# A change to a kernel

A Trainium2 kernel in Tile for eight cores. Each change is traced through the code before it is run; then its result is given, and at the end why.

## The inputs

From the reference program:

~~~python
kernel_name = 'mk_seq_postln_d1_jaxref_r8_1cb8d7'
~~~

The reference program's inputs, by name, type and shape, before any split over the cores:

~~~text
L0_attn_hidden_states: bfloat16 [4, 256, 256]
L0_attn_ln_w: bfloat16 [256]
L0_attn_ln_b: bfloat16 [256]
L0_attn_W_in: bfloat16 [256, 1288]
L0_attn_dt_bias: bfloat16 [8]
L0_attn_A_log: bfloat16 [8]
L0_attn_D: bfloat16 [8]
L0_attn_norm_w: bfloat16 [512]
L0_attn_W_out: bfloat16 [512, 256]
L0_attn_fc1_w: bfloat16 [256, 1024]
L0_attn_fc1_b: bfloat16 [1024]
L0_attn_fc2_w: bfloat16 [1024, 256]
L0_attn_fc2_b: bfloat16 [256]
L0_ffn_w_fc: bfloat16 [640, 256]
L0_ffn_w_proj: bfloat16 [256, 640]
~~~

## The kernel

This version passes the check below.

~~~python
import contextlib
import concourse.bass as bass
import concourse.tile as tile
from concourse import mybir
AF = mybir.ActivationFunctionType
OP = mybir.AluOpType
BF = mybir.dt.bfloat16
F32 = mybir.dt.float32
PSUM = bass.MemoryType.PSUM
EPS = 1e-5
def input_shard_spec():
    every = ("core_a", "core_b", "hbm")
    return {
        "L0_attn_hidden_states": (("core_a", "core_b"), None, None),
        "L0_ffn_w_fc": (every, None),
        "L0_ffn_w_proj": (every, None),
    }
def kernel(tc, ins, outs):
    nc = tc.nc
    x_in = ins["L0_attn_hidden_states"].ap()
    out = outs[0]
    V, S, G, T, Y = nc.vector, nc.scalar, nc.gpsimd, nc.tensor, nc.sync
    with contextlib.ExitStack() as st:
        sb = st.enter_context(tc.sbuf_pool(name="sb", bufs=1))
        ps = st.enter_context(tc.tile_pool(name="ps", bufs=1, space=PSUM))
        st.enter_context(tc.manual_schedule())
        def sbt(shape, dt, name):
            return sb.tile(shape, dt, name=name)
        def bank(n, name, dt=F32):
            return ps.tile([128, 512 if dt == F32 else 1024], dt, name=name, tag=f"b{n}")
        def mm(o, l, r, start=False, stop=False):
            T.matmul(o, l, r, start=start, stop=stop, skip_group_check=True)
        x2 = sbt([128, 2, 256], BF, "x2")
        W = sbt([128, 2, 776], BF, "W")
        Wz = sbt([128, 2, 512], BF, "Wz")
        F1 = sbt([128, 2, 1024], BF, "F1")
        Wo = sbt([128, 4, 256], BF, "Wo")
        F2 = sbt([128, 8, 256], BF, "F2")
        wfs = sbt([80, 256], BF, "wfs")
        wps = sbt([32, 640], BF, "wps")
        rows = sbt([128, 16], BF, "rows")
        lw = sbt([128, 128], BF, "lw")
        rowb = sbt([128, 8], BF, "rowb")
        lwb = sbt([128, 128], BF, "lwb")
        rowd = sbt([128, 256], BF, "rowd")
        w_in = ins["L0_attn_W_in"].ap().rearrange("(c p) n -> p c n", p=128)
        asum = sbt([128, 2], F32, "asum")
        asums = sbt([128, 8, 2, 2], F32, "asums")
        qf = sbt([128, 2, 8, 80], BF, "qf")
        qp = sbt([128, 8, 160], BF, "qp")
        every = sbt([128, 8, 256], BF, "every")
        V.memset(lw[:], 0.0)
        V.memset(lwb[:], 0.0)
        V.memset(rows[:], 0.0)
        V.memset(rowb[:], 0.0)
        V.memset(rowd[:], 0.0)
        Y.dma_start(out=x2[:], in_=x_in[0].rearrange("(h p) f -> p h f", p=128))
        S.dma_start(out=lw[0:2, :], in_=ins["L0_attn_ln_w"].ap().rearrange("(k p) -> k p", p=128))
        S.dma_start(out=lw[2:4, :], in_=ins["L0_attn_ln_b"].ap().rearrange("(k p) -> k p", p=128))
        S.preload_act_table_set("natural_log_exp_and_others")
        S.dma_start(out=lwb[0:4, :], in_=ins["L0_attn_norm_w"].ap().rearrange("(c p) -> c p", p=128))
        S.dma_start(out=lwb[4:12, :], in_=ins["L0_attn_fc1_b"].ap().rearrange("(k p) -> k p", p=128))
        Y.dma_start(out=wfs[:], in_=ins["L0_ffn_w_fc"].ap())
        Y.dma_start(out=W[:], in_=w_in[:, :, 512:1288])
        Y.dma_start(out=wps[:], in_=ins["L0_ffn_w_proj"].ap())
        Y.dma_start(out=Wz[:], in_=w_in[:, :, 0:512])
        Y.dma_start(out=F1[:], in_=ins["L0_attn_fc1_w"].ap().rearrange("(c p) n -> p c n", p=128))
        Y.dma_start(out=Wo[:], in_=ins["L0_attn_W_out"].ap().rearrange("(c p) n -> p c n", p=128))
        Y.dma_start(out=F2[:], in_=ins["L0_attn_fc2_w"].ap().rearrange("(c p) n -> p c n", p=128))
        onesb = sbt([128, 128], BF, "onesb")
        G.memset(onesb[:], 1.0)
        ident = sbt([128, 128], BF, "ident")
        G.affine_select(ident[:], onesb[:], pattern=[[-1, 128]], compare_op=OP.is_equal, fill=0.0,
                        base=0, channel_multiplier=1)
        G.dma_start(out=rows[0:1, 0:8], in_=ins["L0_attn_A_log"].ap().unsqueeze(0))
        G.dma_start(out=rows[0:1, 8:16], in_=ins["L0_attn_dt_bias"].ap().unsqueeze(0))
        tri = sbt([128, 128], BF, "tri")
        G.affine_select(tri[:], onesb[:], pattern=[[1, 128]], compare_op=OP.is_ge, fill=0.0,
                        base=0, channel_multiplier=-1)
        G.dma_start(out=rowb[0:1, 0:8], in_=ins["L0_attn_D"].ap().unsqueeze(0))
        G.dma_start(out=rowd[0:1, :], in_=ins["L0_attn_fc2_b"].ap().unsqueeze(0))
        half_g = G.partition_id() % 2
        cc = st.enter_context(tc.collective(replica_groups=[list(range(8))], sems=7,
                                            shared_outs=[asums[:], qf[:], qp[:], every[:]]))
        xown = sbt([128, 256], BF, "xown")
        G.tensor_copy(xown[:], x2[:, bass.ds(half_g, 1), :].rearrange("p a f -> p (a f)"))
        epst = sbt([128, 1], F32, "epst")
        V.memset(epst[:], EPS)
        tab = sbt([128, 2], F32, "tab")
        V.memset(tab[:, 0:1], 0.0)
        V.memset(tab[:, 1:2], 1.0)
        eps2 = sbt([128, 1], F32, "eps2")
        V.memset(eps2[:], 2048 * EPS)
        mhalf = sbt([128, 1], F32, "mhalf")
        V.memset(mhalf[:], -0.5)
        half_v = V.partition_id() % 2
        ident2 = sbt([128, 128], BF, "ident2")
        V.tensor_scalar(ident2[:], ident[:], 2.0, None, op0=OP.mult)
        maskn = sbt([128, 128], BF, "maskn")
        V.tensor_scalar(maskn[:], tri[:], 1.0, 30000.0, op0=OP.subtract, op1=OP.mult)
        stri = sbt([128, 128], BF, "stri")
        V.tensor_tensor(stri[:], onesb[:], tri[:], op=OP.subtract)
        sel0 = ident[:, 0:1].to_broadcast([128, 128])
        mask4 = maskn[:].unsqueeze(1).to_broadcast([128, 4, 128])
        sm = bank(0, "sm")
        seg = [bank(1 + g, f"seg{g}") for g in range(2)]
        pt = [bank(3, "ptp", BF), bank(4, "pto", BF)]
        wt = bank(5, "wt", BF)
        wb = bank(7, "wb")
        pm = bank(6, "pm")
        pA = pm[:, 256:264]
        def warm(n, b):
            for _ in range(n):
                mm(b[:], ident[:], onesb[:].unsqueeze(1).to_broadcast([128, 4, 128]), start=True, stop=True)
        warm(5, wb)
        mm(pA, sel0, rows[:, 0:8], start=True, stop=True)
        mm(seg[0][:], ident[:], mask4, start=True)
        mm(sm[:, 112:116], lw[:], ident[:, 0:4], start=True, stop=True)
        mm(seg[1][:], ident[:], mask4, start=True)
        st6 = [sbt([128, 6], F32, f"st6{t}") for t in range(2)]
        mv1 = [sbt([128, 2], F32, f"mv1{t}") for t in range(2)]
        rs1 = [sbt([128, 1], F32, f"rs1{t}") for t in range(2)]
        xn = [sbt([128, 256], BF, f"xn{t}") for t in range(2)]
        for t in range(2):
            V.bn_stats(st6[t][:], x2[:, t, :])
            V.bn_aggr(mv1[t][:], st6[t][:])
            S.activation(rs1[t][:], mv1[t][:, 1:2], AF.Ln, bias=epst[:])
            S.activation(rs1[t][:], rs1[t][:], AF.Exp, scale=-0.5)
        Apos = sbt([128, 8], F32, "Apos")
        S.activation(Apos[:], pA, AF.Exp)
        S.preload_act_table_set("softplus")
        wT = sbt([128, 320], BF, "wT")
        V.tensor_scalar(xn[0][:], x2[:, 0, :], mv1[0][:, 0:1], rs1[0][:], op0=OP.subtract, op1=OP.mult)
        lnf = sbt([128, 4], F32, "lnf")
        V.tensor_copy(lnf[:], sm[:, 112:116])
        halfm = sbt([128, 1], F32, "halfm")
        V.tensor_copy(halfm[:], tab[:, bass.ds(half_v, 1)])
        V.tensor_scalar(xn[1][:], x2[:, 1, :], mv1[1][:, 0:1], rs1[1][:], op0=OP.subtract, op1=OP.mult)
        for c in range(2):
            T.transpose(pt[0][:, c * 128:(c + 1) * 128], xn[0][:, c * 128:(c + 1) * 128], ident[:])
        for t in range(2):
            for c in range(2):
                T.transpose(pt[1][:, (t * 2 + c) * 128:(t * 2 + c + 1) * 128], xn[t][:, c * 128:(c + 1) * 128], ident[:])
        for c in range(2):
            T.transpose(wt[:, c * 80:(c + 1) * 80], wfs[:, c * 128:(c + 1) * 128], ident[0:80, 0:80])
        for c in range(5):
            T.transpose(wt[:, 160 + c * 32:192 + c * 32], wps[:, c * 128:(c + 1) * 128], ident[0:32, 0:32])
        mm(pm[:, 0:256], ident2[:], xown[:], start=True)
        pd = pm[:, 272:288]
        mm(sm[:, 48:56], sel0, rowb[:], start=True, stop=True)
        mm(pm[:, 0:256], sel0, rowd[:])
        mm(sm[:, 56:66], lwb[:], ident[:, 0:10], start=True, stop=True)
        cols = sbt([128, 18], F32, "cols")
        Db, nb = cols[:, 0:8], cols[:, 8:18]
        hso = sbt([128, 2, 128], BF, "hso")
        hsp = [sbt([128, 128], BF, f"hsp{c}") for c in range(2)]
        for c in range(2):
            V.tensor_scalar(hsp[c][:], pt[0][:, c * 128:(c + 1) * 128], lnf[:, c:c + 1], lnf[:, 2 + c:3 + c],
                            op0=OP.mult, op1=OP.add)
        S.activation(cols[:], sm[:, 48:66], AF.Copy)
        for c in range(2):
            V.tensor_scalar(hso[:, c, :], pt[1][:, bass.ds(half_v * 256 + c * 128, 128)], lnf[:, c:c + 1], lnf[:, 2 + c:3 + c],
                            op0=OP.mult, op1=OP.add)
        Wc = [sbt([128, 4, 2, 64], BF, f"Wc{c}") for c in range(2)]
        for c, eng in ((0, G), (1, G)):
            eng.tensor_copy(Wc[c][:].rearrange("p k g n -> p g k n"),
                            W[:, c, 256:768].rearrange("p (g k n) -> p g k n", g=2, k=4))
        V.tensor_copy(wT[:], wt[:, 0:320])
        V.tensor_reduce(asum[:], wt[:, 0:320].rearrange("p (w n) -> p w n", w=2), mybir.AxisListType.X, OP.add, apply_absolute_value=True)
        asp = sbt([128, 2, 2], BF, "asp")
        G.tensor_copy(asp[:, 0, :], asum[:])
        G.tensor_tensor(asp[:, 1, :], asum[:], asp[:, 0, :], op=OP.subtract)
        pxb = bank(4, "pxb")
        pxp = bank(3, "pxp")
        mm(pd[:, 0:16], sel0, rows[:, 8:16].unsqueeze(1).to_broadcast([128, 2, 8]))
        mm(pd[:, 0:8], hso[:, 0, :], W[:, 0, 768:776])
        mm(pd[:, 8:16], hsp[0][:], W[:, 0, 768:776])
        mm(pd[:, 8:16], hsp[1][:], W[:, 1, 768:776])
        mm(pd[:, 0:8], hso[:, 1, :], W[:, 1, 768:776], stop=True)
        for c in range(2):
            mm(pxb[:, 0:128], hso[:, c, :], W[:, c, 0:128], start=(c == 0))
        for c in range(2):
            mm(pxb[:, 128:256], W[:, c, 128:256], hso[:, c, :], stop=(c == 1))
        pc = bank(7, "pc")
        for k in range(4):
            for c in range(2):
                mm(pc[:, k * 128:(k + 1) * 128], Wc[c][:, k].rearrange("p g n -> p (g n)"), hso[:, c, :],
                   start=(k == 0 and c == 0), stop=(k == 3 and c == 1))
        for c in range(2):
            mm(pxp[:, 0:256], hsp[c][:], W[:, c, 0:256], start=(c == 0), stop=(c == 1))
        dt = sbt([128, 16], F32, "dt")
        S.activation(dt[:], pd[:, 0:16], AF.Softplus)
        S.preload_act_table_set("exp_and_others")
        dtA = sbt([128, 2, 8], BF, "dtA")
        V.scalar_tensor_tensor(dtA[:], dt[:].rearrange("p (t h) -> p t h", t=2), -1.0,
                               Apos[:].unsqueeze(1).to_broadcast([128, 2, 8]), op0=OP.mult, op1=OP.mult)
        dtAn = sbt([128, 8], BF, "dtAn")
        V.tensor_tensor(dtAn[:], dt[:, 0:8], Apos[:], op=OP.mult)
        mm(sm[:, 72:80], stri[:], dtA[:, 1, :], start=True, stop=True)
        xbs = sbt([128, 512], BF, "xbs")
        V.tensor_copy(xbs[:, 256:512], pxb[:, 0:256])
        ew = sbt([128, 8], F32, "ew")
        xo = xbs[:, 256:384].rearrange("p (g q) -> p g q", g=2)
        xp = xbs[:, 0:128].rearrange("p (g q) -> p g q", g=2)
        CT = sbt([128, 4, 128], BF, "CT")
        for e in range(2):
            V.tensor_copy(CT[:, 2 * e:2 * e + 2, :], pc[:, e * 256:(e + 1) * 256].rearrange("p (k i) -> p k i", k=2))
        V.tensor_copy(xbs[:, 0:256], pxp[:, 0:256])
        S.activation(ew[:], sm[:, 72:80], AF.Exp)
        wp = sbt([128, 8], F32, "wp")
        V.scalar_tensor_tensor(wp[:], dt[:, 8:16], halfm[:], ew[:], op0=OP.mult, op1=OP.mult)
        for g in range(2):
            for k in range(4):
                h = g * 4 + k
                mm(seg[g][:, k * 128:(k + 1) * 128], dtA[:, 0, h:h + 1].to_broadcast([128, 128]), tri[:])
            mm(seg[g][:], tri[:], dtAn[:, g * 4:g * 4 + 4].unsqueeze(2).to_broadcast([128, 4, 128]), stop=True)
        def headmul(eng, dst, src, sc):
            eng.tensor_tensor(dst, src.unsqueeze(2).to_broadcast([128, 2, 4, 64]),
                              sc.rearrange("p (g k) -> p g k", g=2).unsqueeze(3).to_broadcast([128, 2, 4, 64]),
                              op=OP.mult)
        th = [sbt([128, 256], BF, f"th{g}") for g in range(2)]
        xdt = sbt([128, 2, 4, 64], BF, "xdt")
        headmul(G, xdt[:], xo, dt[:, 0:8])
        xw = sbt([128, 2, 4, 64], BF, "xw")
        headmul(G, xw[:], xp, wp[:])
        pg = [bank(4, "pg0"), bank(5, "pg1")]
        L = [sbt([128, 512], BF, f"L{g}") for g in range(2)]
        M = [sbt([128, 512], BF, f"M{g}") for g in range(2)]
        for g in range(2):
            mm(pg[g][:, 0:256], xbs[g * 64:(g + 1) * 64, 384:512], CT[g * 64:(g + 1) * 64, 0:2, :], start=True)
        for g in range(2):
            mm(pg[g][:, 256:512], xbs[g * 64:(g + 1) * 64, 384:512], CT[g * 64:(g + 1) * 64, 2:4, :], stop=True)
            S.activation(L[g][:], seg[g][:], AF.Exp)
        pE = bank(7, "pE")
        for k in range(4):
            for g in range(2):
                h = g * 4 + k
                mm(pE[g * 64:(g + 1) * 64, k * 128:(k + 1) * 128], dtA[:, 0, h:h + 1].to_broadcast([128, 64]), tri[:],
                   start=(k == 0), stop=(k == 3))
        mm(pm[:, 288:292], onesb[:], asp[:].rearrange("p a w -> p (a w)"))
        E = sbt([128, 4, 128], BF, "E")
        S.activation(E[:], pE[:].rearrange("p (k i) -> p k i", k=4), AF.Exp)
        V.tensor_tensor(M[0][:], pg[0][:], L[0][:], op=OP.mult)
        asl = sbt([128, 2, 2], F32, "asl")
        V.tensor_copy(asl[:], pm[:, 288:292].rearrange("p (a w) -> p a w", a=2))
        V.tensor_tensor(M[1][:], pg[1][:], L[1][:], op=OP.mult)
        inc = cc.remote_dma_broadcast_einops(asums[:], asl[:], remote_sem=cc.sems[0], repeat="R p a f -> S p R a f")
        cc.wait_inc(cc.sems[0], inc, acquire=[asums[:]])
        Dx = sbt([128, 2, 4, 64], BF, "Dx")
        headmul(G, Dx[:], xo, Db)
        Ce = sbt([128, 4, 128], BF, "Ce")
        V.tensor_tensor(Ce[:], CT[:], E[:], op=OP.mult)
        pz = [bank(3, "pz0")[:, 0:256], sm[:, 256:512]]
        h1 = sbt([128, 8, 128], BF, "h1")
        ph = [bank(1, "ph0"), bank(2, "ph1")]
        def fc1(n):
            b, k = n // 4, n % 4
            for c in range(2):
                mm(ph[b][:, k * 128:(k + 1) * 128], F1[:, c, n * 128:(n + 1) * 128], hso[:, c, :],
                   start=(n == 0 and c == 0), stop=(k == 3 and c == 1))
        for m in range(4):
            for c in range(2):
                mm(pz[m // 2][:, (m % 2) * 128:(m % 2 + 1) * 128], Wz[:, c, m * 128:(m + 1) * 128], hso[:, c, :],
                   start=(m % 2 == 0 and c == 0), stop=(m % 2 == 1 and c == 1))
        for g in range(2):
            S.activation(th[g][:], pz[g], AF.Tanh, scale=0.5)
        S.preload_act_table_set("gelu_apprx_tanh_and_others")
        for n in range(4):
            fc1(n)
        mm(ph[1][:, 256:512], lwb[:], ident[:, 10:12].unsqueeze(2).to_broadcast([128, 2, 128]), start=True)
        pS = bank(7, "pS")
        for g in range(2):
            mm(pS[g * 64:(g + 1) * 64, 0:256], xbs[:, 128 + g * 64:192 + g * 64], xw[:, g].rearrange("p k q -> p (k q)"),
               start=True, stop=True)
        py = [bank(4, "py0"), bank(5, "py1")]
        def yt(g, k):
            return py[g][(k % 2) * 64:(k % 2 + 1) * 64, (k // 2) * 128:(k // 2 + 1) * 128]
        for g in range(2):
            for k in range(4):
                mm(yt(g, k), xdt[:, g, k, :], M[g][:, k * 128:(k + 1) * 128], start=(k < 2))
        zs = sbt([128, 512], BF, "zs")
        gss = [slice(g * 256, (g + 1) * 256) for g in range(2)]
        def gate(g):
            V.scalar_tensor_tensor(zs[:, gss[g]], th[g][:], 1.0, pz[g], op0=OP.add, op1=OP.mult)
        gate(0)
        Sp = sbt([128, 4, 64], BF, "Sp")
        V.tensor_copy(Sp[:], pS[:, 0:256].rearrange("p (k q) -> p k q", k=4))
        asr = sbt([128, 2], F32, "asr")
        V.tensor_reduce(asr[:], asums[:].rearrange("p r a w -> p w r a"), mybir.AxisListType.XY, OP.add)
        N = 640 * 256
        thr = sbt([128, 2], F32, "thr")
        am = sbt([128, 2], F32, "am")
        ffs = sbt([128, 1], F32, "ffs")
        lt = [sbt([128, 160], BF, f"lt{w}") for w in range(2)]
        ql = [sbt([128, 160], BF, f"ql{w}") for w in range(2)]
        def below(w, eng):
            eng.tensor_scalar(lt[w][:], wT[:, w * 160:(w + 1) * 160], -1.0, thr[:, w:w + 1], op0=OP.mult, op1=OP.is_gt)
        def ternary(w):
            V.scalar_tensor_tensor(ql[w][:], wT[:, w * 160:(w + 1) * 160], thr[:, w:w + 1], lt[w][:], op0=OP.is_gt,
                                   op1=OP.subtract)
        for n in range(4):
            S.activation(h1[:, n, :], ph[0][:, n * 128:(n + 1) * 128], AF.Gelu_apprx_tanh, bias=nb[:, 4 + n:5 + n])
        gate(1)
        V.tensor_scalar(thr[:], asr[:], 0.7 / N, 0.7e-5, op0=OP.mult, op1=OP.max)
        fc1(4)
        for g in range(2):
            for m in range(2):
                mm(py[g][:, m * 128:(m + 1) * 128], Dx[:, g, 2 * m:2 * m + 2, :].rearrange("p k q -> p (k q)"), ident[:])
        for g in range(2):
            gs = slice(g * 64, (g + 1) * 64)
            for k in range(4):
                mm(yt(g, k), Sp[gs, k, :], Ce[gs, k, :], stop=(k >= 2))
        fc1(5)
        fc1(6)
        fc1(7)
        yg = [sbt([128, 2, 128], BF, f"yg{g}") for g in range(2)]
        y2 = [sbt([128, 2, 128], BF, f"y2{g}") for g in range(2)]
        sq = sbt([128, 256], BF, "sq")
        sst = sbt([128, 1], F32, "sst")
        def gated(g):
            V.tensor_tensor(yg[g][:], py[g][:, 0:256].rearrange("p (m i) -> p m i", m=2),
                            zs[:, g * 256:(g + 1) * 256].rearrange("p (m i) -> p m i", m=2), op=OP.mult)
        gated(0)
        below(0, V)
        gated(1)
        ternary(0)
        V.tensor_tensor(y2[1][:], yg[1][:], yg[1][:], op=OP.mult)
        for n in (4, 5):
            S.activation(h1[:, n, :], ph[1][:, (n - 4) * 128:(n - 3) * 128], AF.Gelu_apprx_tanh, bias=nb[:, 4 + n:5 + n])
        S.activation(h1[:, 6:8, :], ph[1][:, 256:512].rearrange("p (k i) -> p k i", k=2), AF.Gelu_apprx_tanh)
        def norm_w(c):
            G.tensor_scalar(Wo[:, c, :], Wo[:, c, :], nb[:, c:c + 1], 512.0 ** 0.5, op0=OP.mult, op1=OP.mult)
        for c in range(3):
            norm_w(c)
        G.tensor_tensor(y2[0][:], yg[0][:], yg[0][:], op=OP.mult)
        norm_w(3)
        pa = bank(3, "pa")
        def out_proj(c):
            mm(pa[:, 0:256], yg[c // 2][:, c % 2, :], Wo[:, c, :], start=(c == 0), stop=(c == 3))
        def fc2(n):
            mm(pm[:, 0:256], h1[:, n, :], F2[:, n, :], stop=(n == 7))
        fc2(0)
        fc2(1)
        out_proj(0)
        fc2(2)
        out_proj(1)
        fc2(3)
        fc2(4)
        pw = bank(7, "pw")
        for c in range(2):
            mm(pw[:, 0:80], onesb[:], ql[0][:, c * 80:(c + 1) * 80], start=(c == 0), stop=(c == 1))
        qc = sbt([128, 2, 80], BF, "qc")
        V.scalar_tensor_tensor(qc[:], pw[:, 0:80].unsqueeze(1).to_broadcast([128, 2, 80]), -1.0 / 256,
                               ql[0][:].rearrange("p (c n) -> p c n", c=2), op0=OP.mult, op1=OP.add)
        pq = bank(4, "pq")
        for c in range(4):
            mm(pq[:, 0:1], y2[c // 2][:, c % 2, :], onesb[:, 0:1], start=(c == 0), stop=(c == 3))
        S.activation(sst[:], pq[:, 0:1], AF.Identity, bias=eps2[:])
        out_proj(2)
        out_proj(3)
        fc2(5)
        fc2(6)
        fc2(7)
        below(1, V)
        ternary(1)
        inc = cc.remote_dma_broadcast_einops(qf[:], qc[:], remote_sem=cc.sems[1], repeat="R p c f -> S p c R f")
        cc.wait_inc(cc.sems[1], inc, acquire=[qf[:]])
        rms = sbt([128, 1], F32, "rms")
        G.tensor_tensor(rms[:], sst[:], mhalf[:], op=OP.pow)
        inc = cc.remote_dma_broadcast_einops(qp[:], ql[1][:], remote_sem=cc.sems[2], repeat="R p f -> S p R f")
        cc.wait_inc(cc.sems[2], inc, acquire=[qp[:]])
        G.tensor_scalar(am[:], asr[:], 1.0 / N, 1e-5, op0=OP.mult, op1=OP.max)
        G.tensor_scalar(ffs[:], am[:, 0:1], am[:, 0:1], 1.0, op0=OP.mult, op1=OP.mult)
        G.tensor_tensor(ffs[:], ffs[:], am[:, 1:2], op=OP.mult)
        pasb = sbt([128, 256], F32, "pasb")
        S.activation(pasb[:], pa[:, 0:256], AF.Copy)
        wb2 = bank(0, "wb2")
        warm(2, wb2)
        vb = sbt([128, 256], BF, "vb")
        v = sbt([128, 256], F32, "v")
        vs = sbt([128, 1], F32, "vs")
        V.scalar_tensor_tensor(vb[:], pasb[:], rms[:], pm[:, 0:256], op0=OP.mult, op1=OP.add, accum_out=vs[:])
        vm = sbt([128, 1], F32, "vm")
        G.tensor_scalar(vm[:], vs[:], -1.0 / 256, None, op0=OP.mult)
        px = [bank(1, "px0", BF), bank(4, "px1", BF)]
        vbT = [sbt([128, 128], BF, f"vbT{c}") for c in range(2)]
        for c in range(2):
            T.transpose(px[c][:, 0:128], vb[:, c * 128:(c + 1) * 128], ident[:])
            V.tensor_copy(vbT[c][:], px[c][:, 0:128])
        V.scalar_tensor_tensor(v[:], pasb[:], rms[:], pm[:, 0:256], op0=OP.mult, op1=OP.add)
        ss2 = sbt([128, 1], F32, "ss2")
        rs2 = sbt([128, 1], F32, "rs2")
        S.activation(sq[:, 0:256], vb[:], AF.Square, scale=-256.0, bias=vs[:], accum_out=ss2[:])
        x1 = sbt([128, 256], F32, "x1")
        fsc = sbt([128, 1], F32, "fsc")
        G.tensor_scalar(ss2[:], ss2[:], 2.0 ** -24, EPS, op0=OP.mult, op1=OP.add)
        G.tensor_tensor(rs2[:], ss2[:], mhalf[:], op=OP.pow)
        G.tensor_scalar(fsc[:], rs2[:], rs2[:], ffs[:], op0=OP.mult, op1=OP.mult)
        G.tensor_scalar(x1[:], v[:], vm[:], rs2[:], op0=OP.add, op1=OP.mult)
        parts = [(0, 2), (2, 4), (4, 5)]
        h2 = [sbt([128, b - a, 128], BF, f"h2{a}") for a, b in parts]
        r2 = [sbt([128, b - a, 128], BF, f"r2{a}") for a, b in parts]
        pf = [bank(2, "pf0"), bank(5, "pf1"), bank(0, "pf2")]
        for i, (a, b) in enumerate(parts):
            for c in range(2):
                for n in range(a, b):
                    mm(pf[i][:, (n - a) * 128:(n - a + 1) * 128], qf[:, c].rearrange("p r f -> p (r f)")[:, n * 128:(n + 1) * 128],
                       vbT[c][:], start=(n == a and c == 0), stop=(n == b - 1 and c == 1))
        def pfv(i):
            a, b = parts[i]
            return pf[i][:, 0:(b - a) * 128].rearrange("p (a b) -> p a b", a=b - a)
        S.activation(r2[1][:], pfv(1), AF.Relu)
        S.activation(h2[1][:], r2[1][:], AF.Square)
        S.preload_act_table_set("natural_log_exp_and_others")
        V.tensor_scalar(r2[0][:], pfv(0), 0.0, None, op0=OP.max)
        V.tensor_tensor(h2[0][:], r2[0][:], r2[0][:], op=OP.mult)
        V.tensor_scalar(r2[2][:], pfv(2), 0.0, None, op0=OP.max)
        V.tensor_tensor(h2[2][:], r2[2][:], r2[2][:], op=OP.mult)
        pz2 = bank(7, "pz2")
        for i in (0, 1, 2):
            a, b = parts[i]
            for n in range(a, b):
                mm(pz2[:, 0:256], h2[i][:, n - a, :], qp[:, :, n * 32:(n + 1) * 32], start=(n == 0), stop=(n == 4))
        v2 = sbt([128, 256], F32, "v2")
        V.scalar_tensor_tensor(v2[:], pz2[:, 0:256], fsc[:], x1[:], op0=OP.mult, op1=OP.add)
        st3 = sbt([128, 6], F32, "st3")
        V.bn_stats(st3[:], v2[:])
        mv3 = sbt([128, 2], F32, "mv3")
        V.bn_aggr(mv3[:], st3[:])
        rs3 = sbt([128, 1], F32, "rs3")
        S.activation(rs3[:], mv3[:, 1:2], AF.Ln, bias=epst[:])
        S.activation(rs3[:], rs3[:], AF.Exp, scale=-0.5)
        mine = sbt([128, 256], BF, "mine")
        vc = sbt([128, 256], BF, "vc")
        V.tensor_scalar(vc[:], v2[:], mv3[:, 0:1], None, op0=OP.subtract)
        V.tensor_scalar(mine[:], vc[:], rs3[:], None, op0=OP.mult)
        outp = out.rearrange("b (h p) f -> p (b h) f", p=128)
        cuts = [0, 30, 62, 95, 128]
        pieces = [slice(a, b) for a, b in zip(cuts, cuts[1:])]
        incs = [cc.remote_dma_broadcast_einops(every[rs], mine[rs, :], remote_sem=cc.sems[3 + p], repeat="R p f -> S p R f")
                for p, rs in enumerate(pieces)]
        for p, rs in enumerate(pieces):
            cc.wait_inc(cc.sems[3 + p], incs[p], acquire=[every[rs]])
            (S, Y)[p % 2].dma_start(out=outp[rs, 1:8, :], in_=every[rs, 1:8, :])
            if p == 0:
                G.dma_start(out=outp[:, 0, :], in_=mine[:])
~~~

## The check

Each version is built for the chip and then run in the instruction-level simulator with its race detector on. The run must end, and the outputs must be finite and agree with the reference within bounds. A version can fail by a data race, a semaphore race, a deadlock, NaN or inf, wrong values, a read of memory that it has not written, or a refusal by the build. The simulator fills memory that was never written with NaN and refuses most reads of bytes that still belong to an earlier tile. Tile gives a tile its slot at its first write; tiles of one tag take their slots in the order in which the code first writes them, while other ready work may be reordered; a deadlock over slots is found when the kernel is built.

## Change 1, to the kernel above

~~~diff
--- before.py
+++ after.py
@@ -80,7 +80,7 @@
         G.dma_start(out=rowb[0:1, 0:8], in_=ins["L0_attn_D"].ap().unsqueeze(0))
         G.dma_start(out=rowd[0:1, :], in_=ins["L0_attn_fc2_b"].ap().unsqueeze(0))
         half_g = G.partition_id() % 2
-        cc = st.enter_context(tc.collective(replica_groups=[list(range(8))], sems=7,
+        cc = st.enter_context(tc.collective(replica_groups=[list(range(8))], sems=8,
                                             shared_outs=[asums[:], qf[:], qp[:], every[:]]))
         xown = sbt([128, 256], BF, "xown")
         G.tensor_copy(xown[:], x2[:, bass.ds(half_g, 1), :].rearrange("p a f -> p (a f)"))
@@ -363,8 +363,9 @@
         fc2(7)
         below(1, V)
         ternary(1)
-        inc = cc.remote_dma_broadcast_einops(qf[:], qc[:], remote_sem=cc.sems[1], repeat="R p c f -> S p c R f")
-        cc.wait_inc(cc.sems[1], inc, acquire=[qf[:]])
+        for c, sem in enumerate((1, 7)):
+            inc = cc.remote_dma_broadcast_einops(qf[:, c], qc[:, c, :], remote_sem=cc.sems[sem], repeat="R p f -> S p R f")
+            cc.wait_inc(cc.sems[sem], inc, acquire=[qf[:, c]])
         rms = sbt([128, 1], F32, "rms")
         G.tensor_tensor(rms[:], sst[:], mhalf[:], op=OP.pow)
         inc = cc.remote_dma_broadcast_einops(qp[:], ql[1][:], remote_sem=cc.sems[2], repeat="R p f -> S p R f")
@@ -379,15 +380,20 @@
         vb = sbt([128, 256], BF, "vb")
         v = sbt([128, 256], F32, "v")
         vs = sbt([128, 1], F32, "vs")
-        V.scalar_tensor_tensor(vb[:], pasb[:], rms[:], pm[:, 0:256], op0=OP.mult, op1=OP.add, accum_out=vs[:])
+        vsh = [sbt([128, 1], F32, f"vs{c}") for c in range(2)]
+        for c in range(2):
+            cs = slice(c * 128, (c + 1) * 128)
+            V.scalar_tensor_tensor(vb[:, cs], pasb[:, cs], rms[:], pm[:, cs], op0=OP.mult, op1=OP.add, accum_out=vsh[c][:])
         vm = sbt([128, 1], F32, "vm")
-        G.tensor_scalar(vm[:], vs[:], -1.0 / 256, None, op0=OP.mult)
         px = [bank(1, "px0", BF), bank(4, "px1", BF)]
         vbT = [sbt([128, 128], BF, f"vbT{c}") for c in range(2)]
         for c in range(2):
             T.transpose(px[c][:, 0:128], vb[:, c * 128:(c + 1) * 128], ident[:])
             V.tensor_copy(vbT[c][:], px[c][:, 0:128])
+            if c == 0:
+                V.tensor_tensor(vs[:], vsh[0][:], vsh[1][:], op=OP.add)
         V.scalar_tensor_tensor(v[:], pasb[:], rms[:], pm[:, 0:256], op0=OP.mult, op1=OP.add)
+        G.tensor_scalar(vm[:], vs[:], -1.0 / 256, None, op0=OP.mult)
         ss2 = sbt([128, 1], F32, "ss2")
         rs2 = sbt([128, 1], F32, "rs2")
         S.activation(sq[:, 0:256], vb[:], AF.Square, scale=-256.0, bias=vs[:], accum_out=ss2[:])
@@ -401,8 +407,8 @@
         h2 = [sbt([128, b - a, 128], BF, f"h2{a}") for a, b in parts]
         r2 = [sbt([128, b - a, 128], BF, f"r2{a}") for a, b in parts]
         pf = [bank(2, "pf0"), bank(5, "pf1"), bank(0, "pf2")]
-        for i, (a, b) in enumerate(parts):
-            for c in range(2):
+        for c in range(2):
+            for i, (a, b) in enumerate(parts):
                 for n in range(a, b):
                     mm(pf[i][:, (n - a) * 128:(n - a + 1) * 128], qf[:, c].rearrange("p r f -> p (r f)")[:, n * 128:(n + 1) * 128],
                        vbT[c][:], start=(n == a and c == 0), stop=(n == b - 1 and c == 1))
~~~

### Trace

1. The hunks, in order.
 - Hunk 1: `sems=7` becomes `sems=8`; `cc.sems` gains index 7.
 - Hunk 2: the one broadcast of `qc` into `qf` on sem 1 becomes two, for c=0 on sem 1 and c=1 on sem 7, each with its own `wait_inc` and `acquire=[qf[:, c]]`.
 - Hunk 3: the `vb` instruction is cut into two column halves, with accumulators `vsh[0]` and `vsh[1]` (SBUF names `vs0`, `vs1`). A new V add forms `vs` after the first `vbT` copy. The G instruction for `vm` moves below the V instruction for `v`.
 - Hunk 4: the first FFN matmuls swap loops, c outside and parts inside. Banks 2, 5 and 0 (`pf0`, `pf1`, `pf2`), indices of `qf` and `vbT`.

2. Semaphore indices. In use: 0 for `asums`, 1 and 7 for `qf`, 2 for `qp`, and `cc.sems[3 + p]` for p=0..3, that is 3, 4, 5, 6. With eight semaphores the indices are 0..7, each used by exactly one broadcast. Could an increment for one half satisfy the wait for the other? The Trainium skill warns that two DMAs in flight on one semaphore can fill each other's count. Here c=0 counts on 1 and c=1 on 7, and each wait takes the `inc` returned by its own broadcast, since `inc` is reassigned and used within the same trip. No semaphore is shared.

3. Shapes of the split broadcast. `qf` is [128, 2, 8, 80], so `qf[:, c]` is [128, 8, 80]. `qc` is [128, 2, 80], so `qc[:, c, :]` is [128, 80]. The pattern `"R p f -> S p R f"` with R=8, p=128, f=80 gives [128, 8, 80]. The `qp` broadcast has the same pattern with f=160. The old form placed rank R's block c at `qf[:, c, R, :]`; the new form places it at the same address. In bytes per partition, c=0 covers 0..1279 and c=1 covers 1280..2559: disjoint, together all of `qf`. Each half is inside `shared_outs`' `qf[:]`.

4. Source readiness. `qc` is written once, by the V instruction reading `pw` and `ql[0]`, before `below(1, V)`. Nothing rewrites it later. Both sends read finished bytes, provided the usual dependency on `qc` is tracked, as it must be for a sliced read of one tile.

5. Could the extra wait close a cycle across cores? Taking the strictest reading, that the waits block the issuing queue: each core sends c=0, waits for all c=0, sends c=1, waits, then computes `rms` and sends `qp`. Every core sends c=0 without needing any peer's c=1. Then c=1 needs only `qc`. `qc` depends on `asums`, finished earlier. `rms` needs `sst`, from `pq`, which needs no `qf`. So no core waits for something behind its own wait on another core.

6. Who orders the matmul reads of `qf`? A matmul with c=0 reads `qf[:, c]` at columns n*128..n*128+127 of the flattened 640, wholly inside half 0, which `acquire=[qf[:, 0]]` covers. A c=1 matmul reads only half 1, covered by the second acquire. No read spans both halves. For n=4 the columns are 512..639, the last of 640.

7. The split of `vb`. Trip c=0: `cs`=0:128, reads `pasb[:, 0:128]`, `rms`, `pm[:, 0:128]`, writes `vb[:, 0:128]` and `vs0`. Trip c=1: columns 128:256, `vs1`. Each has one PSUM tensor (`pm`) and one SBUF tensor, which keeps to the limit of one PSUM tensor input for VectorE in the Trainium skill's PSUM page. The accumulators are F32 [128, 1]. Does any half stay unwritten? 0:128 and 128:256 make the 256 columns of `vb`.
 Does the second accumulation include the first? The outputs are separate tiles, and the accumulator belongs to its own instruction. In the passing code V instructions of many kinds come before the lone accumulating one, and its result is used as a plain row sum; a fresh start for each instruction fits that use, though one accumulation alone does not show it.

8. `vs` under its new writer. V's text order is: half 0, half 1, copy of `px[0]`, add of `vsh[0]` and `vsh[1]` into `vs`, copy of `px[1]`, then `v`. The add is at trip c==0, when both halves were already issued. The same-engine read after write of the `[P,1]` sums needs a semaphore, as the Trainium skill's VectorE page warns; there is an intervening copy, and these are ordinary tile accesses for which Tile emits the wait. Both inputs start at partition 0, so they share a quadrant.
 Readers of `vs`: G's `vm`, now after `v`, and S's Square with `bias=vs[:]`, later still. Both follow the add in the text, so no read meets an unwritten `vs`. The value is the sum over 256 columns, so `scale=-256.0, bias=vs` and `-1.0 / 256` keep their meaning.

9. The moved `vm`. Its reader is `G.tensor_scalar(x1[:], v[:], vm[:], rs2[:])`, further down. On G the next instruction is the `ss2` scaling, which waits for S's Square; Square waits only for `vb` and `vs`. `vm` waits only for V's add. V's copy of `px[1]` waits for PE's second transpose, which waits for `vb` half 1. No loop.

10. Transposes and slots. `px0` takes bank 1 after `ph0`, whose Gelu readers precede; `px1` takes bank 4 after `pq`, read by S into `sst`, which `rms` needs before `vb` exists. First-write order in each bank is unaltered: transpose 0 touches bank 1, transpose 1 bank 4. The add placed between them on V does not hold PE.

11. The swapped matmul loop. New order: c=0: n=0,1 in bank 2; n=2,3 in bank 5; n=4 in bank 0; then c=1 in the same sequence. Three groups are open at once; is one's start clearing another's bits? A start clears only its own 2 KiB bank, and the groups sit in three different banks.
 Bank 2: (c0,n0) start clears and writes columns 0:128; (c0,n1) without start finds clear bits and overwrites 128:256; (c1,n0) and (c1,n1) add, the last with stop. Bank 5 does the same for n=2,3. Bank 0: (c0,n4) starts, (c1,n4) adds and stops. Within each bank the sequence is the same as in the old nest.

12. Slots for `pf`. First writes are now `pf0`, `pf1`, `pf2` all in the c=0 pass, in the same tag order. Bank 2's `ph1` was read by the Gelus, which feed `fc2`, and so precede `vb`. Bank 5's `py1` was read by `gated(1)`. Bank 0's `wb2` came from `warm(2, wb2)` on PE itself; `sm` was read earlier. None of these release on anything after the `pf` matmuls.
 `vbT[0]` is enough for the whole c=0 pass, `vbT[1]` for c=1; both are copied by V with no dependence on PE's `pf` work. V's reads of `px1` (bank 4) and `pm` (bank 6) share no bank with PE's writes to 2, 5, 0. The readers `pfv(i)` follow the c=1 matmul into their bank.

13. Space: two F32 [128, 1] tiles are small growth, so no sum is needed.

14. Weighing. The riskiest new access is the c=1 read of `qf` by the matmuls, closed by `cc.wait_inc(cc.sems[sem], inc, acquire=[qf[:, c]])` with its private semaphore 7. Next is the late `vs`, closed by the V add standing before both readers. No fault remains; the forecast is that the version passes, with residual doubt over the collective helper, whose internals are not printed.

Verdict before the run: it passes the check (chance of passing: 92 in 100).

### Result

The version passed the check.

## Why change 1 passed

A near version read memory that it had not written, or went out of bounds:

~~~text
concourse.bass_interp.WorkerFailure: Worker process crashed during simulation: 1 (exit code 1), 2 (exit code 1), 3 (exit code 1), 4 (exit code 1), 5 (exit code 1), 6 (exit code 1), 7 (exit code 1), 8 (exit code 1)
Worker 1 raised RuntimeError: Attempt to read data for sbuf tensor vs_479 (id: 95) accessed memory that's uninitialized
(The other workers' errors are in this exception's `raised`, and on stderr.)
~~~

From that version to this one:

~~~diff
--- before.py
+++ after.py
@@ -386,5 +386,4 @@
             V.scalar_tensor_tensor(vb[:, cs], pasb[:, cs], rms[:], pm[:, cs], op0=OP.mult, op1=OP.add, accum_out=vsh[c][:])
         vm = sbt([128, 1], F32, "vm")
-        G.tensor_scalar(vm[:], vs[:], -1.0 / 256, None, op0=OP.mult)
         px = [bank(1, "px0", BF), bank(4, "px1", BF)]
         vbT = [sbt([128, 128], BF, f"vbT{c}") for c in range(2)]
@@ -395,4 +394,5 @@
                 V.tensor_tensor(vs[:], vsh[0][:], vsh[1][:], op=OP.add)
         V.scalar_tensor_tensor(v[:], pasb[:], rms[:], pm[:, 0:256], op0=OP.mult, op1=OP.add)
+        G.tensor_scalar(vm[:], vs[:], -1.0 / 256, None, op0=OP.mult)
         ss2 = sbt([128, 1], F32, "ss2")
         rs2 = sbt([128, 1], F32, "rs2")
~~~

The easiest place to break was `vs`. Before the change the accumulating V instruction wrote it directly with `accum_out=vs[:]`. Now the two halves write `vsh[0]` and `vsh[1]`, and `vs` first gets bytes from `V.tensor_tensor(vs[:], vsh[0][:], vsh[1][:], op=OP.add)`, which the code places inside the transpose loop at `c == 0`. Every reader must stand below that line, because a tile read is tied only to writes already traced.

The near version kept `G.tensor_scalar(vm[:], vs[:], -1.0 / 256, None, op0=OP.mult)` just after `vm` is declared, above the loop. No earlier line writes `vs`, so that read had no producer to wait for, and the run stopped with `sbuf tensor vs_479` "uninitialized". The passing version moves this one line below `v`; `bias=vs[:]` in the Square was already below the add.

The other new accesses hold too. Each half of `qf` has its own semaphore, 1 or 7, and its own `acquire=[qf[:, c]]`; a matmul reads only one half. The swapped loop opens three groups, but in banks 2, 5 and 0, and the Trainium skill's PSUM page says a start clears only its own bank.

On a chip. No chip run of this version is shown, and a pass in the simulator leaves that open.

The trace in hindsight. The forecast was right. Step 8 decided it: it found the new writer of `vs` and placed both readers after it, the very order the near version lacks. Step 14 ranks this place second, after the `qf` read; the near run shows `vs` was the place that had failed. Step 5 rested on a strictest guess about `wait_inc`; in fact it executes nothing by default and holds this core's later accesses to the acquired buffer, and no later G instruction here touches an acquired half of `qf`, so the extra wait does not hold G at `rms` or at the `qp` send. Step 7 argued the fresh accumulator from earlier use; the pass agrees with it in the simulator. The pass also settles the residual doubt about the collective helper, for the simulator only.

To carry over. When an accumulator output is split into partial sums, find the line that now first writes the old total and check that every reader, on every engine, stands below it in the code.
